# Attention layer followed by a top-8 mixture of experts and normalization

A Trainium2 kernel in raw Bass, and a series of changes to it. Each change is traced through the code, then its result is given.

Token rows are scattered into `sorted_dram` by expert, and after the attention phase SP loads them back in tiles of 128 rows, expert by expert. PE transposes each tile, runs the up and down matmuls on weights split into high and low halves, and ACT and DVE evacuate PSUM, form the halves and apply the gate; Pool adds the results into `acc_dram` by indirect DMA. Expert weights go through two `raws` buffers into four sets in `WB`, ACT writing the high halves in six pieces and DVE the low halves. Each engine runs its own loop over the tiles, several tiles deep, and only counted semaphores order the engines, with starting credits such as `dve.sem_inc(s_h, 2)`. A final loop normalizes the sums and adds the attention output back.

## The inputs

The reference program's inputs, by name, type and shape:

~~~text
L0_attn_hidden_states: float32 [2, 2048, 512]
L0_attn_Wq: float32 [2048, 512]
L0_attn_bq: float32 [2048]
L0_attn_Wk: float32 [512, 512]
L0_attn_bk: float32 [512]
L0_attn_Wv: float32 [512, 512]
L0_attn_bv: float32 [512]
L0_attn_Wo: float32 [512, 2048]
L0_ffn_wg: float32 [32, 512]
L0_ffn_w1: float32 [32, 512, 192]
L0_ffn_v1: float32 [32, 512, 192]
L0_ffn_w2: float32 [32, 192, 512]
~~~

## The kernel

This version passes the check below. Parts that the changes do not touch are left out, as marked.

~~~python
import concourse.bass as bass
from concourse import mybir
from contextlib import ExitStack
BATCH, SEQ, HID = 2, 2048, 512
HEADS, KV_HEADS, HEAD_DIM = 16, 4, 128
EXPERTS, TOP_K, FFN = 32, 8, 192
P = 128
TOKENS = BATCH * SEQ
TILES = TOKENS // P
BATCH_TILES = SEQ // P
KC = HID // P
GROUP = HEADS // KV_HEADS
CHUNKS = HEADS // GROUP
ATTN_EPS, NORM_EPS = 1e-6, 1e-5
W_COL, ID_COL, ROW = HID, HID + EXPERTS, HID + EXPERTS + 4
PAIR = 2 * P
SPARE = BATCH * P
CAP = SEQ + 2 * P
TRASH = TOKENS
UP = 2 * FFN
W13 = KC * UP
W2H, W2L, W2X = 2 * W13, 2 * W13 + HID, 2 * W13 + 2 * HID
WSET = 2 * W13 + 3 * HID
WSETS = 4
MAX_TILES = TOKENS * TOP_K // P + BATCH * EXPERTS + 2
HALF_TILES = SEQ // P + 1
RING = 4
RAW_N = W13 + 2 * HID
FSTEPS = TOKENS // PAIR
PIECES = [(k * UP, UP) for k in range(KC)] + [(W13, HID), (W13 + HID, HID)]
FRING = 8
XRING = 14
FOUT = 4
def layer(nc, x_in, wkv_in, bq_in, bkv_in, wq_in, wo_in, wg_in, w13_in, w2_in, out):
    f32, f32r, i32, u32 = mybir.dt.float32, mybir.dt.float32r, mybir.dt.int32, mybir.dt.uint32
    ALU, ACT, AX = mybir.AluOpType, mybir.ActivationFunctionType, mybir.AxisListType
    sorted_dram = [nc.dram_tensor(f"sorted_rows{b}", (EXPERTS * CAP, ROW), f32, kind="Internal").ap() for b in range(BATCH)]
    acc_dram = nc.dram_tensor("moe_sum", (TOKENS + SPARE, HID), f32, kind="Internal").ap()
    x2_dram = nc.dram_tensor("after_attention", (TOKENS, HID), f32, kind="Internal").ap()
    ctx = ExitStack()
    with ctx:
        def sb(name, shape, dt=f32):
            return ctx.enter_context(nc.sbuf_tensor(name, shape, dt))
        def sem(name):
            return ctx.enter_context(nc.semaphore(name))
        def wait(eng, s, v):
            if not (isinstance(v, int) and v <= 0):
                eng.wait_ge(s, v)
        def stand(eng):
            eng.sem_inc(s_stood, 1)
        WB = sb("WB", [P, 2 * KC * HEADS * HEAD_DIM + 2 * HEADS * HID], f32r)
        NQ, NM = KC * HEADS * HEAD_DIM, HEADS * HID
# ... lines 53 to 58 left out
        XHF, XLF, SHF, SLF = [sb(name, [P, 2 * HID], f32r) for name in ("XH", "XL", "SH", "SL")]
        XH, XL, SH, SL = [t[:, :].rearrange("p (i k n) -> p i k n", i=2, k=KC) for t in (XHF, XLF, SHF, SLF)]
        RAW = sb("RAW", [P, RAW_N])
        raw2 = [RAW[:, 1024 * i:1024 * (i + 1)] for i in range(2)]
        XF = sb("X", [P, 2 * HID])
        X = XF[:, :].rearrange("p (i n) -> p i n", i=2)
        XN = sb("XN", [P, HID])
        LATE = sb("LATE", [P, RAW_N])
        XRES = LATE[:, 0:2 * HID].rearrange("p (i n) -> p i n", i=2)
        row = LATE[:, 2 * HID:4 * HID].rearrange("p (i n) -> p i n", i=2)
        ksum1 = LATE[:, 4 * HID:5 * HID]
        BIG = sb("BIG", [P, 4112])
# ... lines 71 to 80 left out
        XR, SG, HX, TAIL = 0, 2 * ROW, 2 * ROW + 2 * FFN, ROW - W_COL
        WR = HX + 4 * P
        xr = BIG[:, XR:SG].rearrange("p (i n) -> p i n", i=2)
        hx = BIG[:, HX:WR].rearrange("p (i n) -> p i n", i=2)
        PADROW = WR + RING * TAIL
# ... lines 86 to 127 left out
        AT, ES = MAX_TILES + 2, 4 * EXPERTS
# ... lines 129 to 138 left out
        fa, fx = [WB[:, at:at + n * 2 * HID].bitcast(f32).rearrange("p (r j n) -> p r j n", r=n, j=2)
                  for at, n in ((0, FRING), (WSETS * WSET, XRING))]
        fn = BIG[:, 0:4096].rearrange("p (r j n) -> p r j n", r=FOUT, j=2)
        n = FRING * 2
# ... lines 143 to 147 left out
        PS = ctx.enter_context(nc.psum_tensor("bank", [P, 8 * HID], f32))
# ... lines 149 to 152 left out
        ET, EU, EH, ED = 0, 2 * HID, 4 * HID, 6 * HID
# ... lines 154 to 157 left out
        s_raw = [sem("raw_loaded0"), sem("raw_loaded1")]
        s_whi, s_wlo = sem("weights_high"), sem("weights_low")
        s_x = [sem("x_loaded0"), sem("x_loaded1")]
        s_bs, s_mv, s_ve, s_rs, s_xn = sem("x_stats"), sem("x_meanvar"), sem("x_var_eps"), sem("x_rstd"), sem("x_norm")
# ... lines 162 to 183 left out
        s_ewr, s_ehi, s_elo = [sem("ew_loaded0"), sem("ew_loaded1")], sem("ew_high"), sem("ew_low")
        s_pad0 = sem("padding_ready")
        s_fill = sem("pads_filled")
        s_ld, s_wr, s_T, s_exh, s_exl = sem("rows_loaded"), sem("row_tails"), sem("e_transposed"), sem("e_high"), sem("e_low")
        s_U, s_sg, s_h = sem("e_up"), sem("e_silu"), sem("e_act")
        s_H, s_hh, s_hl = sem("e_act_transposed"), sem("e_act_high"), sem("e_act_low")
        s_D, s_y, s_aid, s_yf = sem("e_down"), sem("e_out"), sem("add_index"), sem("out_free")
        s_add = [sem("e_added0"), sem("e_added1")]
        s_fl, s_fx = [sem(f"f_loaded{r}") for r in range(FRING)], sem("f_x2_loaded")
# ... lines 193 to 196 left out
        def pairs_of(lo, hi, eng, body):
            with eng.Fori(lo // 2, hi // 2) as p:
                body(2 * p, 0)
                body(2 * p + 1, 1)
        A_PLAN = [(0, 2), (2, 16), (16, 18), (18, 32)]
        B_PLAN = [(0, 6), (6, 16), (16, 20), (20, 30), (30, 36)]
        def run_a(eng, body):
            for lo, hi in A_PLAN:
                if hi - lo > 6:
                    pairs_of(lo, hi, eng, body)
                else:
                    for u in range(lo, hi):
                        body(u, u % 2)
        def run_b(eng, body):
            for lo, hi in B_PLAN:
                if hi - lo > 7:
                    pairs_of(lo, hi, eng, lambda t, s, b=lo // BATCH_TILES: body(t, s, b))
                else:
                    for t in range(lo, hi):
                        body(t, t % 2, min(t // BATCH_TILES, 1))
        def live(t, lag=0):
            return not isinstance(t, int) or 0 <= t - lag < TILES
        def each_expert(eng, body):
            eng.wait_ge(s_tabd, 1)
            def one(e, q):
                n = eng.value_load(table[0:1, 2, bass.ds(e, 1)], min_val=2, max_val=2 * HALF_TILES)
                first = eng.value_load(table[0:1, 3, bass.ds(e, 1)], min_val=0, max_val=MAX_TILES)
                body(e, q, first, n)
                return first + n
            with eng.Fori(0, EXPERTS // WSETS - 1) as r:
                for q in range(WSETS):
                    one(r * WSETS + q, q)
            for e in range(EXPERTS - WSETS, EXPERTS):
                total = one(e, e % WSETS)
            return total
        def at(base, parity, size, n):
            return bass.ds(parity * size + base, n)
        def moe_sp(sp):
            def load_weights(e, i):
                to = raws[i]
                sp.dma_start(to[:, 0:W13], w13_in[bass.ds(e, 1), :, :].rearrange("a p n -> p (a n)")).then_inc(s_ewr[i], 16)
                sp.dma_start(to[:, W13:W13 + HID], w2_in[bass.ds(e, 1), 0:P, :].rearrange("a p n -> p (a n)")).then_inc(s_ewr[i], 16)
                for h in range(2):
                    sp.dma_start(to[h * 64:(h + 1) * 64, W13 + HID:RAW_N],
                                 w2_in[bass.ds(e, 1), P:FFN, :].rearrange("a p n -> p (a n)")).then_inc(s_ewr[i], 16)
            def fill_pads(e):
                for b in range(BATCH):
                    cnt = sp.value_load(table[0:1, 4 + b, bass.ds(e, 1)], min_val=0, max_val=SEQ)
                    sp.dma_start(sorted_dram[b][bass.ds(e * CAP + cnt, P), :], padrow[:, b, :]).then_inc(s_fill, 16)
                if isinstance(e, int) and e == EXPERTS - 1:
                    sp.dma_start(sorted_dram[1][bass.ds(e * CAP + cnt + P, P), :], padrow[:, 0, :]).then_inc(s_fill, 16)
            def load_rows(g, src):
                sp.wait_ge(s_T, g + 1)
                sp.wait_ge(s_wr, g + 1)
                sp.wait_ge(s_ld, 16 * g + 16)
                stand(sp)
                parity = g & 1
                sp.dma_start(BIG[:, at(XR, parity, ROW, ROW)], src).then_inc(s_ld, 16)
            def load_x2(f, r):
                sp.dma_start(fx[:, bass.ds(r, 1), :, :].rearrange("p a j n -> p (a j) n"),
                             x2_dram[bass.ds(f * PAIR, PAIR), :].rearrange("(j p) n -> p j n", p=P)).then_inc(s_fx, 16)
            sp.wait_ge(s_m, BATCH * HEADS)
            load_weights(0, 0)
            for i in range(2):
                sp.wait_ge(s_x2st[i], 16 * (TILES // 2))
            sp.wait_ge(s_rt, TILES)
            sp.wait_ge(s_srow, TILES)
            sp.wait_ge(s_rec, 4 * TILES)
            load_weights(1, 1)
            sp.wait_ge(s_elo, 1)
            load_weights(2, 0)
            sp.wait_ge(s_tabd, 1)
            sp.wait_ge(s_pad0, 5)
            fill_pads(0)
            for i in range(2):
                sp.wait_ge(s_sc[i], TILES // 2 * TOP_K * 16)
            sp.dma_start(BIG[:, XR + ROW:XR + ROW + HID], x_in[0:P, :]).then_inc(s_ld, 16)
            def body(e, i, left):
                n = [sp.value_load(table[0:1, b, bass.ds(e, 1)], min_val=1, max_val=HALF_TILES) for b in range(BATCH)]
                first = sp.value_load(table[0:1, 3, bass.ds(e, 1)], min_val=0, max_val=MAX_TILES)
                sp.wait_ge(s_fill, 32 * e + (32 if left > 1 else 48))
                stand(sp)
                if left > 1:
                    fill_pads(e + 1)
                for b in range(BATCH):
                    with sp.Fori(0, n[b]) as t:
                        load_rows((first + n[0] + t) if b else (first + t), sorted_dram[b][bass.ds(e * CAP + t * P, P), :])
                if left > 3:
                    sp.wait_ge(s_elo, e + 2)
                    stand(sp)
                    load_weights(e + 3, 1 - i)
                return first + n[0] + n[1]
            with sp.Fori(0, XRING) as r:
                body(2 * r, 0, EXPERTS)
                load_x2(r, r)
                body(2 * r + 1, 1, EXPERTS)
            for e in range(2 * XRING, EXPERTS):
                total = body(e, e % 2, EXPERTS - e)
            load_rows(total, sorted_dram[0][0:P, :])
            pairs = sp.value_load(pair_n[0:1, 0:1], min_val=EXPERTS, max_val=MAX_TILES // 2)
            for i in range(2):
                sp.wait_ge(s_add[i], 16 * pairs + 16)
                stand(sp)
            def load(f, r):
                sp.dma_start(fa[:, r, :, :], acc_dram[bass.ds(f * PAIR, PAIR), :].rearrange("(j p) n -> p j n", p=P)).then_inc(s_fl[r], 16)
            def store(f, r):
                sp.wait_ge(s_fo, f + 1)
                sp.dma_start(out[bass.ds(f * PAIR, PAIR), :].rearrange("(j p) n -> p j n", p=P), fn[:, r, :, :]).then_inc(s_fst[r], 16)
            for f in range(FRING):
                load(f, f)
            for f in range(FSTEPS):
                store(f, f % FOUT)
                if f + FRING < FSTEPS:
                    load(f + FRING, f)
# ... lines 311 to 314 left out
        def moe_pe(pe):
            pe.sem_inc(s_T, 2)
            pe.sem_inc(s_U, 1)
            pe.sem_inc(s_H, 1)
            pe.sem_inc(s_D, 1)
            pe.wait_ge(s_cmp, 1)
            for i in range(2):
                last = nc.tensor.matmul(bank[6 + i][0:1, 0:MAX_TILES], col[:, i:i + 1], iota_g[:, :], start=True, stop=True)
            last.then_inc(s_tmm, 1)
            def rows_t(g, s):
                pe.wait_ge(s_ld, 16 * g + 32)
                pe.wait_ge(s_exl, g)
                for k in range(KC):
                    last = nc.tensor.transpose(et[s][:, k * P:(k + 1) * P], xr[:, s, k * P:(k + 1) * P], ident[:, :])
                last.then_inc(s_T, 1)
# ... lines 330 to 339 left out
            def act_t(g, s):
                pe.wait_ge(s_h, g + 3)
                pe.wait_ge(s_hl, g + 2)
                for c in range(2):
                    last = nc.tensor.transpose(eh[s][:, c * P:(c + 1) * P], hx[:, s, c * P:(c + 1) * P], ident[:, :])
                last.then_inc(s_H, 1)
            def down(g, s, off):
                pe.wait_ge(s_hl, g + 4)
                pe.wait_ge(s_y, g + 3)
                w2h, w2l, w2x = [WB[:, bass.ds(off + o, HID)] for o in (W2H, W2L, W2X)]
                nc.tensor.matmul(ed[s], SL[:, s, 0, :], w2h, start=True, stop=False)
                nc.tensor.matmul(ed[s], SH[:, s, 0, :], w2h, start=False, stop=False)
                nc.tensor.matmul(ed[s], SH[:, s, 0, :], w2l, start=False, stop=False)
                nc.tensor.matmul(ed[s], SL[:, s, 1, :], w2x, start=False, stop=False)
                nc.tensor.matmul(ed[s], SH[:, s, 1, :], w2x, start=False, stop=True).then_inc(s_D, 1)
            def slot_at(i):
                return pe.value_load(at_tile[0:1, 0, bass.ds(i, 1)], min_val=0, max_val=(WSETS - 1) * WSET)
            pe.wait_ge(s_ld, 32)
            for k in range(KC):
# ... lines 359 to 374 left out
        def moe_act(act):
            act.sem_inc(s_y, 2)
            def weights_high(e, q, i, piece):
                if piece == 0:
                    act.wait_ge(s_ewr[i], (e - i) * 32 + 64)
                src, n = PIECES[piece]
                to = q * WSET + (src if src < W13 else W2H if src == W13 else W2X)
                nc.scalar.activation(WB[:, to:to + n], raws[i][:, src:src + n], ACT.Copy).then_inc(s_ehi, 1)
            def rows_high(g, parity):
                act.wait_ge(s_T, g + 3)
                act.wait_ge(s_U, g)
                nc.scalar.activation(XHF[:, at(0, parity, HID, HID)], PS[:, at(ET, parity, HID, HID)], ACT.Copy).then_inc(s_exh, 1)
            def silu(g, parity):
                act.wait_ge(s_U, g + 2)
                act.wait_ge(s_h, g + 1)
                nc.scalar.activation(BIG[:, at(SG, parity, FFN, FFN)], PS[:, at(EU, parity, HID, FFN)], ACT.Silu).then_inc(s_sg, 1)
            def act_high(g, parity):
                act.wait_ge(s_H, g + 3)
                act.wait_ge(s_D, g + 2)
                nc.scalar.activation(SHF[:, at(0, parity, HID, 2 * P)], PS[:, at(EH, parity, HID, 2 * P)], ACT.Copy).then_inc(s_hh, 1)
            def evacuate(g, parity):
                act.wait_ge(s_D, g + 4)
                act.wait_ge(s_yf, g + 3)
                nc.scalar.activation(XF[:, at(0, parity, HID, HID)], PS[:, at(ED, parity, HID, HID)], ACT.Copy).then_inc(s_y, 1)
            nc.scalar.activation(fnm[:, 0, 0:1], mhalf[:, :], ACT.Silu)
            act.wait_ge(s_q, 4 * TILES)
            for e in range(2):
                for piece in range(len(PIECES)):
                    weights_high(e, e, e, piece)
            act.wait_ge(s_T, 3)
            nc.scalar.activation(XHF[:, 0:HID], PS[:, ET:ET + HID], ACT.Copy).then_inc(s_exh, 1)
            def body(e, q, first, n):
                more = not (isinstance(e, int) and e + 2 >= EXPERTS)
                def tile(g, split):
                    same = g & 1
                    other = (g + 1) & 1
                    rows_high(g + 1, other)
                    silu(g, same)
                    act_high(g - 1, other)
                    evacuate(g - 2, same)
                    if split:
                        for piece in range(len(PIECES)):
                            weights_high(e + 2, (q + 2) % WSETS, q % 2, piece)
                tile(first, more)
                with act.Fori(1, n) as i:
                    tile(first + i, False)
            total = each_expert(act, body)
            act_high(total - 1, 1)
            evacuate(total - 2, 0)
            evacuate(total - 1, 1)
            for p in range(FSTEPS // FRING):
                for r in range(FRING):
                    act.wait_ge(s_fnm, FRING * p + r + 1)
                    if r >= FOUT:
                        act.wait_ge(s_fst[r % FOUT], 16 * (2 * p + r // FOUT))
                    elif p:
                        act.wait_ge(s_fst[r % FOUT], 16 * (2 * p))
                    for j in range(2):
                        last = nc.scalar.activation(fn[:, r % FOUT, j, :], fa[:, r, j, :], ACT.Identity, bias=fnm[:, r, j:j + 1],
                                                    scale=frs[:, r, j:j + 1])
                    last.then_inc(s_fn, 1)
        def moe_dve(dve):
            dve.wait_ge(s_rk, 2 * TILES)
            dve.wait_ge(s_posf, TILES)
            dve.wait_ge(s_cnt0, 2)
            tab = [0]
            def done(inst):
                tab[0] += 1
                inst.then_inc(s_tab, 1)
            def settled():
                dve.wait_ge(s_tab, tab[0])
            done(nc.vector.tensor_copy(count[:, 1, :], carry[:, :]))
            settled()
            done(nc.vector.tensor_scalar(ti[:, :, :], count[:, :, :], float(P - 1), None, ALU.add))
            settled()
            done(nc.vector.tensor_scalar(ti[:, :, :], ti[:, :, :], P.bit_length() - 1, None, ALU.arith_shift_right))
            settled()
            done(nc.vector.tensor_scalar(tn[:, 0:2, :], ti[:, :, :], 1.0, None, ALU.max))
            done(nc.vector.memset(step[:, 0, :], 0.0))
            settled()
            done(nc.vector.tensor_tensor(tn[:, 2, :], tn[:, 0, :], tn[:, 1, :], ALU.add))
            settled()
            done(nc.vector.tensor_tensor_scan(tn[:, 3, :], tn[:, 2, :], step[:, 0, :], 0.0, ALU.add, ALU.add))
            settled()
            done(nc.vector.tensor_copy(ti[:, 0, 0:1], tn[:, 3, EXPERTS - 1:EXPERTS]))
            settled()
            done(nc.vector.tensor_scalar(ti[:, 0, 1:2], ti[:, 0, 0:1], 1, None, ALU.arith_shift_right))
            settled()
            done(nc.vector.tensor_copy(odd[:, 0:1], ti[:, 0, 1:2]))
            settled()
            done(nc.vector.scalar_tensor_tensor(odd[:, 1:2], odd[:, 0:1], -2.0, tn[:, 3, EXPERTS - 1:EXPERTS], ALU.mult, ALU.add))
            settled()
            done(nc.vector.tensor_tensor(tn[:, 3, :], tn[:, 3, :], tn[:, 2, :], ALU.subtract))
            done(nc.vector.tensor_copy(step[:, 1, 1:EXPERTS], tn[:, 2, 0:EXPERTS - 1]))
            done(nc.vector.memset(step[:, 1, 0:1], 0.0))
            done(nc.vector.memset(step[:, 0, :], float(WSET)))
            settled()
            done(nc.vector.memset(step[:, 0, :].rearrange("p (r q) -> p r q", q=WSETS)[:, :, 0:1], float((1 - WSETS) * WSET)))
            for i in (1, 2):
                done(nc.vector.tensor_tensor(tn[:, i, EXPERTS - 1:EXPERTS], tn[:, i, EXPERTS - 1:EXPERTS], odd[:, 1:2], ALU.add))
            done(nc.vector.tensor_tensor(odd[:, 2:3], odd[:, 0:1], odd[:, 1:2], ALU.add))
            settled()
            done(nc.vector.memset(step[:, 0, 0:1], 0.0))
            nc.vector.tensor_copy(table[:, 0:4, :], tn[0:1, :, :])
            nc.vector.tensor_copy(pair_n[:, :], odd[0:1, 2:3])
            nc.vector.tensor_copy(table[:, 4:6, :], count[0:1, :, :]).then_inc(s_tabd, 1)
            settled()
            for i, src in ((0, step[:, 0, :]), (1, step[:, 1, :]), (2, tn[:, 3, :])):
                done(nc.vector.tensor_tensor_reduce(oh[:, i, :], ident[:, 0:EXPERTS], src, 1.0, 0.0, ALU.mult, ALU.add, col[:, i:i + 1]))
            settled()
            dve.wait_ge(s_pad0, 5)
            nc.vector.tensor_scalar(iota_g[:, :], iota_g[:, :], col[:, 2:3], None, ALU.is_ge).then_inc(s_cmp, 1)
            dve.wait_ge(s_tmm, 1)
            nc.vector.memset(at_tile[:, 0, 0:2], 0)
            for i in range(2):
                last = nc.vector.tensor_copy(at_tile[:, i, 2:2 + MAX_TILES], bank[6 + i][0:1, 0:MAX_TILES])
            last.then_inc(s_tiles, 1)
            dve.wait_ge(s_o, 4 * TILES)
            nc.vector.memset(SH[:, 0, 0:2, :].bitcast(f32), 0.0)
            nc.vector.memset(SL[:, 0, 0:2, :].bitcast(f32), 0.0)
            done(nc.vector.memset(hx[:, 1, :], 0.0))
            settled()
            dve.sem_inc(s_exl, 1)
            dve.sem_inc(s_h, 2)
            dve.sem_inc(s_hl, 2)
            dve.sem_inc(s_wr, 2)
            dve.sem_inc(s_aid, 1)
            def weights_low(e, q, i, piece):
                dve.wait_ge(s_ehi, len(PIECES) * e + piece + 1)
                w = WB[:, q * WSET:(q + 1) * WSET]
                src, n = PIECES[piece]
                if src < W13:
                    low, high, rows = w[:, W13 + src:W13 + src + n], w[:, src:src + n], slice(0, P)
                elif src == W13:
                    low, high, rows = w[:, W2L:W2L + n], w[:, W2H:W2H + n], slice(0, P)
                else:
                    low, high, rows = w[64:P, W2X:W2X + n], w[64:P, W2X:W2X + n], slice(64, P)
                last = nc.vector.tensor_tensor(low, raws[i][rows, src:src + n], high.bitcast(f32), ALU.subtract)
                if piece + 1 == len(PIECES):
                    last.then_inc(s_elo, 1)
            def tail_at(g):
                return ((g + RING) & (RING - 1)) * TAIL
            def rows_low(g, parity):
                dve.wait_ge(s_T, g + 3)
                dve.wait_ge(s_aid, g)
                nc.vector.tensor_copy(BIG[:, bass.ds(tail_at(g) + WR, TAIL)], BIG[:, at(XR + W_COL, parity, ROW, TAIL)]).then_inc(s_wr, 1)
                dve.wait_ge(s_exh, g + 1)
                nc.vector.tensor_tensor(XLF[:, at(0, parity, HID, HID)], PS[:, at(ET, parity, HID, HID)],
                                        XHF[:, at(0, parity, HID, HID)].bitcast(f32), ALU.subtract).then_inc(s_exl, 1)
            def gate(g, parity, e):
                dve.wait_ge(s_sg, g + 1)
                dve.wait_ge(s_H, g + 1)
                dve.wait_ge(s_wr, g + 3)
                w = BIG[:, bass.ds(tail_at(g) + e + WR, 1)]
                nc.vector.scalar_tensor_tensor(BIG[:, at(HX, parity, 2 * P, P)], BIG[:, at(SG, parity, FFN, P)], w,
                                               PS[:, at(EU + FFN, parity, HID, P)], ALU.mult, ALU.mult)
                shape, twice = (P, 2, FFN - P), "p (a n) -> p a n"
                nc.vector.scalar_tensor_tensor(BIG[:, at(HX + P, parity, 2 * P, P)].rearrange(twice, a=2),
                                               BIG[:, at(SG + P, parity, FFN, FFN - P)].rearrange(twice, a=1).to_broadcast(shape), w,
                                               PS[:, at(EU + FFN + P, parity, HID, FFN - P)].rearrange(twice, a=1).to_broadcast(shape),
                                               ALU.mult, ALU.mult).then_inc(s_h, 1)
            def act_low(g, parity):
                dve.wait_ge(s_hh, g + 2)
                nc.vector.tensor_tensor(SLF[:, at(0, parity, HID, 2 * P)], PS[:, at(EH, parity, HID, 2 * P)],
                                        SHF[:, at(0, parity, HID, 2 * P)].bitcast(f32), ALU.subtract).then_inc(s_hl, 1)
            def add_index(g, parity):
                dve.wait_ge(s_yf, g + 3)
                nc.vector.tensor_copy(aidx[:, at(0, parity, 1, 1)], BIG[:, bass.ds(tail_at(g) + (WR + ID_COL - W_COL), 1)]).then_inc(s_aid, 1)
            for e in range(2):
                for piece in range(len(PIECES)):
                    weights_low(e, e, e, piece)
            dve.wait_ge(s_T, 3)
            nc.vector.tensor_copy(BIG[:, WR:WR + TAIL], BIG[:, XR + W_COL:XR + ROW]).then_inc(s_wr, 1)
            dve.wait_ge(s_exh, 1)
            nc.vector.tensor_tensor(XLF[:, 0:HID], PS[:, ET:ET + HID], XHF[:, 0:HID].bitcast(f32), ALU.subtract).then_inc(s_exl, 1)
            def body(e, q, first, n):
                more = not (isinstance(e, int) and e + 2 >= EXPERTS)
                def tile(g, split):
                    same = g & 1
                    other = (g + 1) & 1
                    rows_low(g + 1, other)
                    gate(g, same, e)
                    act_low(g - 1, other)
                    add_index(g - 2, same)
                    if split:
                        for piece in range(len(PIECES)):
                            weights_low(e + 2, (q + 2) % WSETS, q % 2, piece)
                tile(first, more)
                with dve.Fori(1, n) as i:
                    tile(first + i, False)
            total = each_expert(dve, body)
            act_low(total - 1, 1)
            add_index(total - 2, 0)
            add_index(total - 1, 1)
            def stats(f, r):
                dve.wait_ge(s_fl[r], (f - r) * (16 // FRING) + 16)
                for j in range(2):
                    nc.vector.bn_stats(fbs[:, r, j, :], fa[:, r, j, :]).then_inc(s_fbs, 1)
            def aggregate(f, r):
                dve.wait_ge(s_fbs, 2 * f + 2)
                stand(dve)
                for j in range(2):
                    nc.vector.bn_aggr(fmv[:, r, j, :], fbs[:, r, j, :]).then_inc(s_fmv, 1)
            def shift(f, r):
                dve.wait_ge(s_frs, f + 1)
                nc.vector.scalar_tensor_tensor(fnm[:, r, :], fmv[:, r, :, 0], -1.0, frs[:, r, :], ALU.mult, ALU.mult).then_inc(s_fnm, 1)
            def add(f):
                dve.wait_ge(s_fn, f + 1)
                if f % XRING == 0:
                    dve.wait_ge(s_fx, 16 * min(f + XRING, FSTEPS))
                nc.vector.tensor_tensor(fn[:, f % FOUT, :, :], fx[:, f % XRING, :, :], fn[:, f % FOUT, :, :], ALU.add).then_inc(s_fo, 1)
            for f in range(FSTEPS):
                stats(f, f % FRING)
                if f >= 2:
                    add(f - 2)
                aggregate(f, f % FRING)
                if f >= 1:
                    shift(f - 1, (f - 1) % FRING)
            shift(FSTEPS - 1, (FSTEPS - 1) % FRING)
            add(FSTEPS - 2)
            add(FSTEPS - 1)
        def moe_pool(pool, add_rows):
            pool.sem_inc(s_yf, 3)
            pool.wait_ge(s_tiles, 1)
            pairs = pool.value_load(pair_n[0:1, 0:1], min_val=EXPERTS, max_val=MAX_TILES // 2)
            with pool.Fori(0, pairs) as p:
                for s in range(2):
                    g = 2 * p + s
                    first = pool.value_load(at_tile[0:1, 1, bass.ds(g + 2, 1)], min_val=0, max_val=MAX_TILES)
                    even, whole = (first + 1) >> 1, first >> 1
                    pool.wait_ge(s_y, g + 5)
                    pool.wait_ge(s_aid, g + 4)
                    pool.wait_ge(s_add[0], 16 * even + 16)
                    pool.wait_ge(s_add[1], 16 * whole + 16)
                    stand(pool)
                    add_rows(s, X[:, s, :])
                    if s == 0:
                        pool.wait_ge(s_add[1], 16 * p + 16)
                    else:
                        pool.wait_ge(s_add[0], 16 * p + 32)
                    pool.sem_inc(s_yf, 1)
            with pool.Fori(0, FSTEPS // FRING) as p:
                for r in range(FRING):
                    f = FRING * p + r
                    pool.wait_ge(s_fmv, 2 * f + 2)
                    stand(pool)
                    nc.gpsimd.tensor_scalar(fve[:, r, :], fmv[:, r, :, 1], NORM_EPS, None, ALU.add).then_inc(s_fve, 1)
                    pool.wait_ge(s_fve, f + 1)
                    nc.gpsimd.tensor_tensor(frs[:, r, :], fve[:, r, :], mhalf2[:, :], ALU.pow).then_inc(s_frs, 1)
        @block.sync
        def _(sp):
            x_tiles = x_in.rearrange("(t p) n -> p t n", p=P)
            def load_x(u, s, t):
                wait(sp, s_xn, u - 1)
                sp.dma_start(X[:, s, :], x_in[bass.ds(t * P, P), :]).then_inc(s_x[s], 16)
            load_x(0, 0, 0)
            sp.dma_start(raw2[0], wkv_in[0]).then_inc(s_raw[0], 16)
            sp.dma_start(raw2[1], wkv_in[1]).then_inc(s_raw[1], 16)
            load_x(1, 1, 1)
            sp.dma_start(bkv, bkv_in.to_broadcast((P, 2 * HID))).then_inc(s_bias, 16)
            for k in (2, 3):
                sp.wait_ge(s_wlo, k - 1)
                sp.dma_start(raw2[k % 2], wkv_in[k]).then_inc(s_raw[k % 2], 16)
            sp.dma_start(wg[:, :, :], wg_in.rearrange("(k p) n -> p k n", p=P)).then_inc(s_wg, 16)
            def a_body(u, s):
# ... lines 640 to 667 left out
            def load_wo(b):
                for c in range(HEADS // 2):
                    if b == 0 and c < 2:
                        sp.wait_ge(s_wlo, KC + 15 + c)
                    else:
                        sp.wait_ge(s_m, HEADS * b + 2 * c - 2)
                    sp.dma_start(raw2[c % 2].rearrange("p (a n) -> p a n", a=2),
                                 wo_in[2 * c:2 * c + 2, :, :].rearrange("a p n -> p a n")).then_inc(s_raw[c % 2], 16)
# ... lines 676 to 699 left out
        def _(pe):
            def split_matmuls(ps, terms, start=True, stop=True, inc=None):
                for i, (w, m) in enumerate(terms):
                    last = nc.tensor.matmul(ps, w, m, start=start and i == 0, stop=stop and i == len(terms) - 1)
                return last
            def three(wh, wl, mh, ml):
                return [(wl, mh), (wh, ml), (wh, mh)]
            def t_x(u, s, du=1):
                pe.wait_ge(s_xn, u + 1)
                wait(pe, s_xl, u)
                if isinstance(u, int) and u in (TILES + 2, TILES + BATCH_TILES + 2):
                    pe.wait_ge(s_ktc, 1 + (u - TILES) // BATCH_TILES)
                for k in range(KC):
                    last = nc.tensor.transpose(pt[:, k * P:(k + 1) * P], XN[:, k * P:(k + 1) * P], ident[:, :])
                last.then_inc(s_xt, 1)
# ... lines 715 to 727 left out
            def kv_clear(b):
                wait(pe, s_kvev, b)
                for i in range(2):
                    nc.tensor.matmul(pkv[i][:, :], zero[:, 0:P], zero, start=True, stop=False, skip_group_check=True)
            def kv_add(u, s, stop=False):
                pe.wait_ge(s_sk, u + 1)
                pe.wait_ge(s_vx, u + 1)
                n = HEAD_DIM + 1
                for h in range(KV_HEADS):
                    last = nc.tensor.matmul(pkv[h // 2][:, (h % 2) * 256:(h % 2) * 256 + n], sk[:, s, h * P:(h + 1) * P],
                                            vx[:, s, h, 0:n], start=False, stop=stop, skip_group_check=True)
                last.then_inc(s_acc, 1)
            def a_body(u, s):
                kv_tile(u, s)
                if isinstance(u, int) and u == 0:
                    return
                if isinstance(u, int) and u in (1, 17):
                    kv_clear(u // 16)
                kv_add(u - 1, 1 - s, stop=isinstance(u, int) and u == 16)
# ... lines 747 to 775 left out
            def b_body(t, s, b):
                fixed = isinstance(t, int)
                for c in range(CHUNKS):
# ... lines 779 to 799 left out
                    if not fixed or 0 <= j - 3 < 4 * TILES:
                        i, cc = (c - 3) % 2, (c - 3) % 4
                        tile_parity = s if c == 3 else 1 - s
                        ot = t if c == 3 else t - 1
                        pe.wait_ge(s_slo, j - 2)
                        if cc == 0:
# ... lines 806 to 831 left out
        def _(act):
            def x_high(u, s, free, at_least):
                act.wait_ge(s_xt, u + 1)
                wait(act, free, at_least)
                nc.scalar.activation(XH[:, s, :, :].rearrange("p k n -> p (k n)"), pt[:, :], ACT.Copy).then_inc(s_xh, 1)
            def x_norm(u, s):
                act.wait_ge(s_rs, u + 1)
                wait(act, s_xt, u)
                nc.scalar.activation(XN[:, :], X[:, s, :], ACT.Identity, bias=nmr[:, 0:1], scale=rs[:, 0:1]).then_inc(s_xn, 1)
            def w_high(dst, src, sem_loaded, value):
                act.wait_ge(sem_loaded, value)
                nc.scalar.activation(dst, src, ACT.Copy).then_inc(s_whi, 1)
# ... lines 844 to 864 left out
            def kv_out(b):
                act.wait_ge(s_acc, BATCH_TILES * (b + 1))
                for i in range(2):
                    last = nc.scalar.activation(kvs[b][:, 2 * i:2 * i + 2, :],
                                                pkv[i][:, :].rearrange("p (h n) -> p h n", h=2)[:, :, 0:HEAD_DIM + 1], ACT.Copy)
                last.then_inc(s_kvev, 1)
# ... lines 871 to 881 left out
            def fold(b):
                act.wait_ge(s_kt, b + 1)
                nc.scalar.activation(kvt[:, :, :].rearrange("p h n -> p (h n)"), pt[:, :], ACT.Copy).then_inc(s_ktc, 1)
                for h in range(HEADS):
                    act.wait_ge(s_m, HEADS * b + h + 1)
                    nc.scalar.activation(m_hi[:, h * HID:(h + 1) * HID], pq[h % 2][:, :], ACT.Copy).then_inc(s_mhi, 1)
            def b_body(t, s, b):
                fixed = isinstance(t, int)
                for c in range(CHUNKS):
# ... lines 891 to 911 left out
                    if c == 2 and (not fixed or t + 1 < TILES):
                        x_high(t + TILES + 1, 1 - s, s_q, 4 * t) if not (fixed and t == 0) else x_high(TILES + 1, 1, s_v, TILES)
                    if c == 1 and live(t, 2):
                        act.wait_ge(s_2rs, t - 1)
# ... lines 916 to 948 left out
            def mean_var(src, slot, s_stats, s_out, n, s_used):
                wait(dve, s_used, n - 1)
                nc.vector.bn_stats(bst[:, slot, :], src).then_inc(s_stats, 1)
                dve.wait_ge(s_stats, n)
                stand(dve)
                nc.vector.bn_aggr(mv[:, slot, :], bst[:, slot, :]).then_inc(s_out, 1)
            def x_stats(u, s, loads):
                dve.wait_ge(s_x[s], 16 * loads)
                mean_var(X[:, s, :], 0, s_bs, s_mv, u + 1, s_rs)
            def x_low(u, s):
                dve.wait_ge(s_xh, u + 1)
                hi = XH[:, s, :, :].rearrange("p k n -> p (k n)")
                nc.vector.tensor_tensor(XL[:, s, :, :].rearrange("p k n -> p (k n)"), pt[:, :], hi.bitcast(f32),
                                        ALU.subtract).then_inc(s_xl, 1)
            def w_low(lo, hi, src, n):
                dve.wait_ge(s_whi, n)
                nc.vector.tensor_tensor(lo, src, hi.bitcast(f32), ALU.subtract).then_inc(s_wlo, 1)
# ... lines 966 to 1009 left out
            def fold(b):
                for h in range(HEADS):
                    dve.wait_ge(s_mhi, HEADS * b + h + 1)
                    cols = slice(h * HID, (h + 1) * HID)
                    nc.vector.tensor_tensor(m_lo[:, cols], pq[h % 2][:, :], m_hi[:, cols].bitcast(f32), ALU.subtract).then_inc(s_mlo, 1)
            def norm_rec(j, i, b, c):
                dve.wait_ge(s_sq, j + 1)
                for h in range(GROUP):
                    cols = slice(h * P, (h + 1) * P)
                    nc.vector.tensor_tensor_reduce(prod[:, cols], e[:, i, cols], ksumb[b][:, c * P:(c + 1) * P], 1.0, ATTN_EPS,
                                                   ALU.mult, ALU.add, nrm[:, h:h + 1]).then_inc(s_red, 1)
                dve.wait_ge(s_red, GROUP * j + GROUP)
                nc.vector.reciprocal(rec[:, i, :], nrm[:, :]).then_inc(s_rec, 1)
# ... lines 1023 to 1044 left out
            def ranks(t):
                dve.wait_ge(s_rank, t + 1)
                wait(dve, s_rk, 2 * t)
                nc.vector.tensor_tensor(rank[:, :], pr[:, 64:64 + EXPERTS], carry[:, :], ALU.add).then_inc(s_rk, 1)
                dve.wait_ge(s_rk, 2 * t + 1)
                nc.vector.tensor_tensor(carry[:, :], pr[:, 128:128 + EXPERTS], carry[:, :], ALU.add).then_inc(s_rk, 1)
# ... lines 1051 to 1067 left out
            def list_places(t, s):
                wait(dve, s_id, 2 * t)
                nc.vector.tensor_copy(srow[:, s, ID_COL:ID_COL + 1], idf[:, :]).then_inc(s_id, 1)
                dve.wait_ge(s_id, 2 * t + 1)
                nc.vector.tensor_scalar(idf[:, :], idf[:, :], float(P), None, ALU.add).then_inc(s_id, 1)
                dve.wait_ge(s_posf, t + 1)
                nc.vector.scalar_tensor_tensor(pos[:, s, :], ixf[:, s, :], float(CAP), posf[:, :], ALU.mult, ALU.add).then_inc(s_pos, 1)
# ... lines 1075 to 1120 left out
        def _(pool):
# ... lines 1122 to 1128 left out
            def add_rows(s, rows):
                nc.gpsimd.indirect_dma_start(acc_dram[:, :], bass.IndirectOffsetOnAxis(aidx[:, s:s + 1], 0), rows, None,
                                             compute_op=ALU.add).then_inc(s_add[s], 16)
# ... lines 1132 to 1142 left out
            for s in range(2):
                nc.gpsimd.iota(aidx[:, s:s + 1], [[0, 1]], base=TRASH + s * P, channel_multiplier=1).then_inc(s_pad0, 1)
            pool.wait_ge(s_const, 1)
            rstd(0, s_mv, s_ve, s_rs, 1, s_xn)
# ... lines 1147 to 1152 left out
            pool.wait_ge(s_tz, 16 * (SPARE // P))
            pool.wait_ge(s_pad0, 2)
            for s in range(2):
                add_rows(s, zero)
# ... lines 1157 to 1167 left out
            def b_body(t, s, b):
                fixed = isinstance(t, int)
                for c in range(CHUNKS):
# ... lines 1171 to 1180 left out
                    if c == 0 and fixed and t == TILES + 1:
                        pool.wait_ge(s_st, 4 * TILES)
                        nc.gpsimd.memset(BIG[:, WR:PADROW + BATCH * ROW], 0.0).then_inc(s_pad0, 1)
                        pool.wait_ge(s_pad0, 3)
                        nc.gpsimd.iota(padrow[:, :, HID + EXPERTS:ROW], [[P, BATCH], [0, ROW - ID_COL]], base=TRASH, channel_multiplier=1,
                                       allow_small_or_imprecise_dtypes=True).then_inc(s_pad0, 1)
                        nc.gpsimd.iota(iota_g, [[1, MAX_TILES]], base=0, channel_multiplier=0,
                                       allow_small_or_imprecise_dtypes=True).then_inc(s_pad0, 1)
                    if c > 0 and live(t, 4):
                        send(t - 4, s, (t - 4) // BATCH_TILES if fixed else b, 3 * c - 3, min(3 * c, TOP_K))
            run_b(pool, b_body)
            moe_pool(pool, add_rows)
def kernel(**inputs):
# ... lines 1194 to 1212 left out
    args = [nc.dram_tensor(k, v.shape, mybir.dt.from_np(v.dtype), kind="ExternalInput").ap() for k, v in arrays.items()]
    out = nc.dram_tensor("out", (TOKENS, HID), mybir.dt.float32, kind="ExternalOutput").ap()
# ... lines 1215 to 1219 left out
~~~

## The check

Each version is built for the chip and then run in the instruction-level simulator with its race detector on. The run must end, and the outputs must be finite and agree with the reference within bounds. A version can fail by a data race (a PSUM bank conflict among them), a semaphore race, a deadlock, NaN or inf, wrong values, a read of memory that it has not written, or a refusal by the build. The simulator fills memory that was never written with NaN and refuses most reads of bytes that still belong to an earlier tile.

## Change 1, to the kernel above

This one passes the check and is taken as given; a later change starts from it.

~~~diff
--- before.py
+++ after.py
@@ -274,7 +274,7 @@
             def body(e, i, left):
                 n = [sp.value_load(table[0:1, b, bass.ds(e, 1)], min_val=1, max_val=HALF_TILES) for b in range(BATCH)]
                 first = sp.value_load(table[0:1, 3, bass.ds(e, 1)], min_val=0, max_val=MAX_TILES)
-                sp.wait_ge(s_fill, 32 * e + (32 if left > 1 else 48))
+                sp.wait_ge(s_fill, 32 * e + 32)
                 stand(sp)
                 if left > 1:
                     fill_pads(e + 1)
@@ -409,12 +409,19 @@
                     same = g & 1
                     other = (g + 1) & 1
                     rows_high(g + 1, other)
+                    if split:
+                        weights_high(e + 2, (q + 2) % WSETS, q % 2, 0)
                     silu(g, same)
+                    if split:
+                        weights_high(e + 2, (q + 2) % WSETS, q % 2, 1)
                     act_high(g - 1, other)
+                    if split:
+                        weights_high(e + 2, (q + 2) % WSETS, q % 2, 2)
+                        weights_high(e + 2, (q + 2) % WSETS, q % 2, 3)
                     evacuate(g - 2, same)
                     if split:
-                        for piece in range(len(PIECES)):
-                            weights_high(e + 2, (q + 2) % WSETS, q % 2, piece)
+                        weights_high(e + 2, (q + 2) % WSETS, q % 2, 4)
+                        weights_high(e + 2, (q + 2) % WSETS, q % 2, 5)
                 tile(first, more)
                 with act.Fori(1, n) as i:
                     tile(first + i, False)
~~~

## Change 2, on top of change 1

~~~diff
--- before.py
+++ after.py
@@ -274,7 +274,7 @@
             def body(e, i, left):
                 n = [sp.value_load(table[0:1, b, bass.ds(e, 1)], min_val=1, max_val=HALF_TILES) for b in range(BATCH)]
                 first = sp.value_load(table[0:1, 3, bass.ds(e, 1)], min_val=0, max_val=MAX_TILES)
-                sp.wait_ge(s_fill, 32 * e + 32)
+                sp.wait_ge(s_fill, 32 * e + (32 if left > 1 else 48))
                 stand(sp)
                 if left > 1:
                     fill_pads(e + 1)
@@ -560,11 +560,15 @@
                     same = g & 1
                     other = (g + 1) & 1
                     rows_low(g + 1, other)
+                    if split:
+                        weights_low(e + 2, (q + 2) % WSETS, q % 2, 0)
                     gate(g, same, e)
+                    if split:
+                        weights_low(e + 2, (q + 2) % WSETS, q % 2, 1)
                     act_low(g - 1, other)
                     add_index(g - 2, same)
                     if split:
-                        for piece in range(len(PIECES)):
+                        for piece in range(2, len(PIECES)):
                             weights_low(e + 2, (q + 2) % WSETS, q % 2, piece)
                 tile(first, more)
                 with dve.Fori(1, n) as i:
~~~

The change restores the last expert's larger `s_fill` wait and moves DVE's `weights_low` pieces 0 and 1 to just after `rows_low` and `gate`, leaving pieces 2 to 5 at the end. Two things are to be checked: whether ACT can raise `s_ehi` for pieces 0 and 1 without needing later DVE work, and whether PE has finished with the `WB` ranges those pieces overwrite.

In `tile(g)`, DVE's `rows_low(g + 1, other)` waits for `s_exh` at `g + 2`, the increment of ACT's `rows_high(g + 1, other)`. ACT's next step, in the version it starts from, is `weights_high` piece 0, which waits only for `s_ewr[i]`. SP issues that load ahead of tile `g + 1`'s rows: `load_weights(2, 0)` precedes all bodies, and `load_weights(e + 3, 1 - i)` closes the previous body. With `min_val=2` tiles per expert, tile `g + 1` belongs to the current body. Piece 1 follows `silu(g, same)`, whose `s_sg` count `gate` has awaited. Neither piece needs later DVE work.

Set `(q + 2) % WSETS` last served expert `e - 2`. Two tiles or more of expert `e - 1` lie between, so its last tile is at most `g - 3`. `rows_high(g + 1, other)` waited for `s_U` at `g + 1`; tile k's up matmuls bring it to k + 2, so those through `g - 1` are done, matmuls completing in program order by the Trainium skill's TensorE page. For experts 0 and 1 the target sets have served no expert, and `dve.wait_ge(s_o, 4 * TILES)` precedes every low write.

Verdict: it passes the check.

Result: the version passed the check.

## Change 3, to the kernel above

~~~diff
--- before.py
+++ after.py
@@ -553,7 +553,11 @@
                     same = g & 1
                     other = (g + 1) & 1
                     rows_low(g + 1, other)
+                    if split:
+                        weights_low(e + 2, (q + 2) % WSETS, q % 2, 0)
                     gate(g, same, e)
+                    if split:
+                        weights_low(e + 2, (q + 2) % WSETS, q % 2, 1)
                     act_low(g - 1, other)
                     add_index(g - 2, same)
                     if split:
~~~

The change adds `weights_low` calls for pieces 0 and 1 after `rows_low` and `gate` in DVE's `tile`, keeping the closing loop over all pieces and ACT's order. Two things are to be checked: whether ACT can reach `weights_high` and raise `s_ehi` while DVE waits ahead of `gate`, and whether the second writes of pieces 0 and 1 are ordered after the first and leave equal values.

At tile 0 of expert 0 the new call waits for `s_ehi` at 6 * 2 + 1 = 13. ACT raises it after `rows_high(1)`, `silu(0)`, `act_high(-1)` and `evacuate(-2)`, which ask for `s_h` 1, `s_H` 2, `s_D` 2 and `s_yf` 1. The credits of 2 on `s_h` and `s_hl`, 2 on `s_y` and 3 on `s_yf` meet these and the waits of PE's `act_t(-1)` and `down(-2)`. None asks for `gate(0)`, so DVE's wait ends.

Piece 0 of expert 2 is then written to the first 384 low columns of set 2, and written there again by `for piece in range(len(PIECES)):`. Both calls wait for 13, which the first has already seen. The first write carries no increment, since `last.then_inc(s_elo, 1)` belongs to piece 5. The waits between ask for `s_wr` 3, `s_hh` 1, `s_yf` 1 and the like, all reachable without that write.

The two writes to `WB` are therefore unordered: a data race. Both subtract the same operands, because `raws[0]` is refilled only after `s_elo` reaches 3. The values agree and a chip would not be harmed.

Verdict: it fails with a data race.

Result: the version failed with a data race.

~~~text
RaceCondition: Single-core race (core 0)
WRITE(WB) without proper synchronization with prior op WRITE(WB) which is DVE instruction #2651, but this WRITE is only synchronized with DVE instructions through #2648.
Prior Instruction I-10473 : DVE TensorTensor wait:S[ew_high]>=R[DVE_tmp_10470] out=[dt.float32r@WB_set+10752:[[32768, 128], [1, 384]]] in=[dt.float32@RAW_set:[[2560, 128], [1, 384]], dt.float32@WB_set+9216:[[32768, 128], [1, 384]]] op=AluOpType.subtract 
Current Instruction I-10570 : DVE TensorTensor wait:S[ew_high]>=R[DVE_tmp_10470] out=[dt.float32r@WB_set+10752:[[32768, 128], [1, 384]]] in=[dt.float32@RAW_set:[[2560, 128], [1, 384]], dt.float32@WB_set+9216:[[32768, 128], [1, 384]]] op=AluOpType.subtract 
~~~

## Change 4, to the kernel above

~~~diff
--- before.py
+++ after.py
@@ -498,7 +498,6 @@
             dve.sem_inc(s_h, 2)
             dve.sem_inc(s_hl, 2)
             dve.sem_inc(s_wr, 2)
-            dve.sem_inc(s_aid, 1)
             def weights_low(e, q, i, piece):
                 dve.wait_ge(s_ehi, len(PIECES) * e + piece + 1)
                 w = WB[:, q * WSET:(q + 1) * WSET]
@@ -516,7 +515,6 @@
                 return ((g + RING) & (RING - 1)) * TAIL
             def rows_low(g, parity):
                 dve.wait_ge(s_T, g + 3)
-                dve.wait_ge(s_aid, g)
                 nc.vector.tensor_copy(BIG[:, bass.ds(tail_at(g) + WR, TAIL)], BIG[:, at(XR + W_COL, parity, ROW, TAIL)]).then_inc(s_wr, 1)
                 dve.wait_ge(s_exh, g + 1)
                 nc.vector.tensor_tensor(XLF[:, at(0, parity, HID, HID)], PS[:, at(ET, parity, HID, HID)],
@@ -553,11 +551,15 @@
                     same = g & 1
                     other = (g + 1) & 1
                     rows_low(g + 1, other)
+                    if split:
+                        weights_low(e + 2, (q + 2) % WSETS, q % 2, 0)
                     gate(g, same, e)
+                    if split:
+                        weights_low(e + 2, (q + 2) % WSETS, q % 2, 1)
                     act_low(g - 1, other)
                     add_index(g - 2, same)
                     if split:
-                        for piece in range(len(PIECES)):
+                        for piece in range(2, len(PIECES)):
                             weights_low(e + 2, (q + 2) % WSETS, q % 2, piece)
                 tile(first, more)
                 with dve.Fori(1, n) as i:
@@ -603,7 +605,7 @@
                     first = pool.value_load(at_tile[0:1, 1, bass.ds(g + 2, 1)], min_val=0, max_val=MAX_TILES)
                     even, whole = (first + 1) >> 1, first >> 1
                     pool.wait_ge(s_y, g + 5)
-                    pool.wait_ge(s_aid, g + 4)
+                    pool.wait_ge(s_aid, g + 3)
                     pool.wait_ge(s_add[0], 16 * even + 16)
                     pool.wait_ge(s_add[1], 16 * whole + 16)
                     stand(pool)
~~~

The change drops DVE's initial `s_aid` increment and the `s_aid` wait in `rows_low`, lowers Pool's wait to `g + 3`, and moves `weights_low` pieces 0 and 1 earlier. Two things are to be checked: whether each tail slot's reads by `gate` and `add_index` precede its overwrite by `rows_low`, and whether ACT can raise `s_ehi` for those pieces while DVE waits ahead of `gate`.

Tail slots follow `((g + RING) & (RING - 1)) * TAIL` with `RING` 4. In `tile(0)`, `add_index(-2)` reads slot 2 of the tails in `BIG`. In `tile(1)`, `rows_low(2)` copies a new tail into slot 2. The deleted `dve.wait_ge(s_aid, g)` was the line tying that copy to the index read.

The `s_ehi` waits in between are met by ACT without `add_index(-2)`, and what remains ahead of the copy in `rows_low` is `s_T` at 5. That is two credits plus the transposes of tiles 0, 1 and 2, and `rows_t(2)` waits for `s_exl` at 2: one credit plus the `XLF` subtract of tile 0. That subtract stands before the expert loop, so it proves nothing about `add_index(-2)`, which comes later in DVE's order. The write of `BIG` is unordered with the earlier read, and this is a data race. Pool's wait at `g + 3` matches the removed credit and adds no fault.

The early pieces do not stop DVE first. At tile 0 ACT reaches `weights_high` after steps that ask for `s_h` 1, `s_H` 2, `s_D` 2 and `s_yf` 1, and none of these asks for `gate(0)`.

Verdict: it fails with a data race.

Result: the version failed with a data race.

~~~text
RaceCondition: Single-core race (core 0)
WRITE(BIG) without proper synchronization with prior op READ(BIG) which is DVE instruction #2656, but this WRITE is only synchronized with DVE instructions through #2648.
Prior Instruction I-10552 : DVE TensorCopy out=[dt.int32@aidx_set:R[DVE_tmp_10565][[2, 128], [1, 1]]] in=[dt.float32@BIG_set:R[DVE_tmp_10561][[4112, 128], [1, 1]]]  update:S[add_index]++1
Current Instruction I-10593 : DVE TensorCopy out=[dt.float32@BIG_set:R[DVE_tmp_10616][[4112, 128], [1, 36]]] in=[dt.float32@BIG_set:R[DVE_tmp_10604][[4112, 128], [1, 36]]]  update:S[row_tails]++1
~~~
